# Block attention and a capacity-limited mixture of experts with shared experts

A Trainium2 kernel in raw Bass, and a series of changes to it. Each change is traced through the code, then its result is given.

The kernel normalises `x`, attends within blocks of 64 rows, adds and normalises again, then sends each token to two of sixteen experts with at most `CAP` tokens each. The five engine queues run separate programs, and counted semaphores order every hand-over between them. The vector queue finds each expert's cut-off by a radix search over the logits, with the tensor queue totalling the counts, while the shared experts run in the gaps. The experts in use then run in loops bounded by a run-time count `n`: the gpsimd queue gathers rows from `htab` and scatters weighted results to `ytab`, with four slots (`AHEAD`) in rotation. At the end the tensor queue adds `y`, loaded back from `ytab`, to the shared results in PSUM, and a last norm and residual give the output.

## The inputs

The reference program's inputs, by name, type and shape:

~~~text
L0_attn_x: float32 [4, 512, 128]
L0_ffn_gate_w: float32 [128, 16]
L0_ffn_gate_b: float32 [16]
L0_ffn_ew1: float32 [16, 128, 256]
L0_ffn_ew3: float32 [16, 128, 256]
L0_ffn_ew2: float32 [16, 256, 128]
L0_ffn_sw1: float32 [2, 128, 256]
L0_ffn_sw3: float32 [2, 128, 256]
L0_ffn_sw2: float32 [2, 256, 128]
~~~

## The kernel

This version passes the check below.

~~~python
from contextlib import ExitStack
import concourse.bass as bass
import numpy as np
from concourse import mybir
B, T, D, E, H, S = 4, 512, 128, 16, 256, 2
N = B * T
NT = N // 128
CAP = 320
CH = 8
CW = N // CH
HB = H // 128
SLOT_ROWS = (128, 128, 64)
HW = 132
EPS = 1e-5
UNASSIGNED = -1.0e38
ROUNDS = 8
SU = S * HB
ZEROED = 64
AHEAD = 4
START = 4
C_ID, C_BLOCK, C_BEFORE, C_DELTA = 0, 128, 256, 384
C_IOTA = 512
C_CAND = C_IOTA + 384
C_STEP = C_CAND + 3 * (2 * ROUNDS + 1)
C_EIX = C_STEP + 2 * ROUNDS
C_PLACE = C_EIX + E
C_SPREAD = C_PLACE + 1
C_SLOT = C_SPREAD + E
C_GBASE = C_SLOT + 3
C_CBASE = C_GBASE + 1
C_PAD = C_CBASE + 1
C_ALL = C_PAD + HW
def constants():
    c = np.zeros((128, C_ALL), np.float32)
    p = np.arange(128)
    c[:, C_ID:C_ID + 128] = np.eye(128)
    same = p[:, None] // CH == p[None, :] // CH
    c[:, C_BLOCK:C_BLOCK + 128] = same
    c[:, C_BEFORE:C_BEFORE + 128] = same & (p[:, None] < p[None, :])
    c[:, C_DELTA:C_DELTA + 128] = np.eye(128) - np.eye(128, k=1)
    c[:, C_IOTA:C_IOTA + 384] = np.arange(384)
    for k in range(2 * ROUNDS):
        step = 4 ** (ROUNDS - 1 - k % ROUNDS) * (65536 if k < ROUNDS else 1)
        c[:, C_CAND + 3 * k:C_CAND + 3 * k + 3] = step * np.arange(1, 4)
        c[:, C_STEP + k] = step
    c[:, C_EIX:C_EIX + E] = np.arange(E)
    c[:, C_PLACE] = p // CH + 1
    c[:, C_SPREAD:C_SPREAD + E] = p[:, None] == CH * np.arange(E)
    for k in range(3):
        c[:, C_SLOT + k] = p + 128 * k
    c[:, C_GBASE] = CAP * (p // CH)
    c[:, C_CBASE] = CW * (p % CH)
    c[:, C_PAD + D] = -1.0
    return c
def build(nc, x, gate_w, gate_b, ew1, ew3, ew2, sw1, sw3, sw2, consts, out):
    f32, bf16, f16, i32 = mybir.dt.float32, mybir.dt.bfloat16, mybir.dt.float16, mybir.dt.int32
    ALU, ACT, AX = mybir.AluOpType, mybir.ActivationFunctionType, mybir.AxisListType.X
    v, s_, g_ = nc.vector, nc.scalar, nc.gpsimd
    ctx = ExitStack()
    with ctx:
        def sb(name, shape, dt=f32):
            return ctx.enter_context(nc.sbuf_tensor(name, shape, dt))
        def sem(name):
            return ctx.enter_context(nc.semaphore(name))
        htab = nc.dram_tensor("htab", [N + 1, HW], f32).ap()
        ytab = nc.dram_tensor("ytab", [2 * N, D], f32).ap()
        def tiled(ap):
            v = ap.rearrange("(a q rp r2) d -> r2 rp q a d", q=64, rp=2, r2=2)
            return [[v[r2][rp] for rp in range(2)] for r2 in range(2)]
        def tiles(buf):
            v = buf[:, :, :].rearrange("p (a rp) d -> p rp a d", rp=2)
            return [[v[64 * r2:64 * r2 + 64, rp] for rp in range(2)] for r2 in range(2)]
        def move(eng, dst, src, done):
            for r2 in range(2):
                for rp in range(2):
                    eng.dma_start(dst[r2][rp], src[r2][rp]).then_inc(done, 16)
        cst = sb("cst", [128, C_ALL])
        xs_in = sb("x_in", [128, NT, D])
        xn = sb("xn", [128, NT, D + 2])
        xnT = sb("xnT", [128, NT, 128])
        P = sb("P", [128, NT, 128])
        x1 = sb("x1", [128, NT, D])
        h = sb("h", [128, NT, HW])
        hT = sb("hT", [128, NT * 128])
        ones = sb("ones", [128, 2])
        zeros = sb("zeros", [128, 512])
        bn = [sb(f"bn{k}", [128, NT, 6]) for k in range(4)]
        mv = [sb(f"mv{k}", [128, NT, 2]) for k in range(4)]
        var = [sb(f"var{k}", [128, NT]) for k in range(4)]
        rstd = [sb(f"rstd{k}", [128, NT]) for k in range(4)]
        nmean = [sb(f"nmean{k}", [128, NT]) for k in range(4)]
        shift = [sb(f"shift{k}", [128, NT]) for k in range(4)]
        lsum = sb("lsum", [128, NT])
        lsq = sb("lsq", [128, NT])
        half = sb("half", [128, 4])
        lg = sb("lg", [128, NT, E])
        mx = sb("mx", [128, NT])
        ex = sb("ex", [128, NT, E])
        sc = sb("sc", [128, NT, E])
        inv = sb("inv", [128, NT])
        top = sb("top", [128, NT, 8])
        pick = sb("pick", [128, NT, 8], mybir.dt.uint32)
        oh1 = sb("oh1", [128, NT, E])
        oh2 = sb("oh2", [128, NT, E])
        asg = sb("asg", [128, NT, E], bf16)
        bias = sb("bias", [128, E])
        gw = sb("gw", [128, E])
        wmP = sb("wmP", [128, 2, E, CH])
        onesb = sb("onesb", [128, 128], bf16)
        blockb = sb("blockb", [128, 128], bf16)
        beforef = cst[:, C_BEFORE:C_BEFORE + 128]
        deltah = sb("deltah", [128, 128], f16)
        ident = cst[:, C_ID:C_ID + 128]
        act = sb("act", [128, E])
        rank = sb("rank", [128, E])
        used = sb("used", [128, E])
        at_place = sb("at_place", [128, E])
        lval = sb("lval", [128, 1])
        lspread = sb("lspread", [128, E], bf16)
        elist = sb("elist", [128, E])
        e320 = sb("e320", [128, E + 1])
        elist_i = sb("elist_i", [128, E + 1], i32)
        K = sb("K", [128, CW])
        m32 = sb("m32", [128, CW], i32)
        s32 = sb("s32", [128, CW], i32)
        part = sb("part", [128, 2, CW], i32)
        hi = sb("hi", [128, CW])
        lo = sb("lo", [128, CW])
        key2 = sb("key2", [128, CW])
        assigned = sb("assigned", [128, CW])
        junk = sb("junk", [128, 3, CW])
        above = sb("above", [128, CW])
        base = sb("base", [128, 1])
        cand = sb("cand", [128, 3])
        nextc = sb("nextc", [128, 3])
        cnt = sb("cnt", [128, 3], bf16)
        dec3 = sb("dec3", [128, 3])
        dec = sb("dec", [128, 1])
        tot = sb("tot", [128, 2])
        ties = sb("ties", [128, CW])
        aboves = sb("aboves", [128, CW])
        tied = sb("tied", [128, CW])
        rem = sb("rem", [128, 1])
        offs = sb("offs", [128, 2])
        off = sb("off", [128, 1])
        gstart = sb("gstart", [128, 1])
        R = sb("R", [128, CW + 1], f16)
        Dl = sb("Dl", [128, CW + 1], f16)
        w1s = sb("w1s", [128, S, H])
        w3s = sb("w3s", [128, S, H])
        w2s = sb("w2s", [128, S * HB, D])
        w2m = sb("w2m", [128, S * HB, D])
        sil = sb("sil", [128, 2, 512])
        upc = sb("upc", [128, 2, 512])
        gu = sb("gu", [128, 4 * SU, 512])
        ge = sb("ge", [128, 2, 384], f16)
        tokf = sb("tokf", [128, 3 * (E + AHEAD)])
        idx = sb("idx", [128, AHEAD, 3], i32)
        ne1 = sb("ne1", [128, AHEAD, 3])
        dst = sb("dst", [128, AHEAD, 3], i32)
        wdiff = sb("wdiff", [128, AHEAD, 3])
        wslot = sb("wslot", [128, AHEAD, 3])
        xg = sb("xg", [128, AHEAD, 3, HW])
        w1e = sb("w1e", [128, AHEAD, H])
        w3e = sb("w3e", [128, AHEAD, H])
        w2e = sb("w2e", [128, AHEAD, HB, D])
        xgT = sb("xgT", [128, 2, CAP])
        sile = sb("sile", [128, HB, CAP])
        gue = sb("gue", [128, HB, CAP])
        ye = sb("ye", [128, 2, 3, D])
        y = sb("y", [128, 2 * NT, D])
        total = sb("total", [128, NT, D])
        res = xs_in
        bank = [ctx.enter_context(nc.psum_tensor(f"bank{i}", [128, 512], f32)) for i in range(8)]
        P_BANK = ((0, 1, 2), (3, 5, 6))
        G_BANK, U_BANK = (1, 2), (3, 5)
        SG_BANK, SU_BANK = (0, 1), (3, 5)
        SUM_BANK = (4, 0, 7, 1)
        def group(b, last=False):
            return slice(8 * (b % 2) + b // 2, 8 * (b % 2) + 8, 2) if last else slice(4 * b, 4 * b + 4)
        def group_tiles(b, last=False):
            return range(NT)[group(b, last)]
        def attended_pair(t):
            return bank[4 + (t // 2) % 4][:, 0:2 * (D + 2)].rearrange("p (t d) -> p t d", t=2)
        def attended(t):
            return attended_pair(t)[:, t % 2, :]
        def of_slot(ap, j):
            return ap[:, bass.ds(j, 1)]
        def load_tiles(eng, buf, src, half_, done):
            a = CH // 2 * half_
            for r2 in range(2):
                for rp in range(2):
                    eng.dma_start(tiles(buf)[r2][rp][:, a:a + CH // 2], tiled(src)[r2][rp][:, a:a + CH // 2]).then_inc(done, 16)
        s_id, s_const, s_w, s_bias = sem("identity_loaded"), sem("constants_loaded"), sem("weights_loaded"), sem("bias_loaded")
        s_x = [sem("x_first_half_loaded"), sem("x_second_half_loaded")]
        s_zero, s_pad, s_hw = sem("zeros_set"), sem("pad_row_written"), sem("htab_written")
        s_half, s_set, s_cc = sem("half_set"), sem("fills_set"), sem("constants_cast")
        s_var = [sem(f"var{k}_ready") for k in range(4)]
        s_r = [sem(f"rstd{k}_ready") for k in range(4)]
        s_xn, s_xt, s_xtc = sem("xn_ready"), sem("x_transposed"), sem("xT_copied")
        s_sc, s_ex, s_pv, s_a2 = sem("scores_ready"), sem("probs_ready"), sem("attn_ready"), sem("attn_normed")
        s_h, s_ht, s_htc, s_lg = sem("h_ready"), sem("h_transposed"), sem("hT_copied"), sem("logits_ready")
        s_lmx, s_gex = sem("logits_centred"), sem("gate_exp_ready")
        s_h1 = sem("choices_in_h")
        s_asg, s_nct = sem("assigned_ready"), sem("expert_counts_ready")
        s_lval, s_spread, s_list = sem("list_values_ready"), sem("list_spread"), sem("list_ready")
        s_wm, s_kt = sem("masked_logits_ready"), sem("expert_major_ready")
        s_cnt, s_tot = sem("counts_ready"), sem("totals_ready")
        s_up, s_sil, s_gu, s_w2m = sem("shared_up_done"), sem("shared_silu_done"), sem("shared_gu_done"), sem("mean_w2_ready")
        s_eq, s_eqt, s_R, s_D, s_Dc = (sem("ties_counted"), sem("tie_totals"), sem("rows_ready"), sem("differences_ready"),
                                       sem("differences_copied"))
        s_ge, s_G, s_tok = sem("slots_compared"), sem("prefix_rows_ready"), sem("tokens_of_slots")
        s_wl = [sem(f"expert_weights{k}_loaded") for k in range(AHEAD)]
        s_gat = [sem(f"rows{k}_gathered") for k in range(AHEAD)]
        s_sct = [sem("rows_scattered_even"), sem("rows_scattered_odd")]
        s_idx, s_dst = sem("index_copied"), sem("destinations_ready")
        s_gt, s_gtc = sem("gathered_transposed"), sem("gathered_T_copied")
        s_eu, s_es, s_eg, s_ed, s_yc = (sem("expert_up_done"), sem("expert_silu_done"), sem("expert_gu_done"),
                                        sem("expert_down_done"), sem("expert_out_copied"))
        s_yl = [sem("y_group0_loaded"), sem("y_group1_loaded"), sem("y_groups23_loaded")]
        s_sum = sem("result_summed")
        s_n4, s_fin, s_out = sem("result_normed"), sem("result_ready"), sem("out_written")
        s_v, s_dv = sem("vector_step"), sem("vector_end_step")
        counts_from_start = (s_sil, s_gu, s_gt, s_dst, s_yc, s_gtc, s_eg, s_ed, s_tok, s_G)
        def places(eng, n, body):
            with eng.Fori(0, E - AHEAD + 1, AHEAD) as i:
                with eng.If(i < n):
                    for k in range(AHEAD):
                        with eng.If(i + k < n):
                            body(i + k, k)
        def loaded(j, k):
            return 48 // AHEAD * (j - k) + 48
        def scattered(eng, n):
            eng.wait_ge(s_sct[0], 48 * ((n + 1) // 2) + ZEROED)
            eng.wait_ge(s_sct[1], 48 * (n // 2) + ZEROED)
        def load_results(eng, r2):
            for g in range(2):
                for c in range(2):
                    a = CH * c + 4 * g
                    eng.dma_start(tiles(y)[r2][0][:, a:a + 4], tiled(ytab[:, :])[r2][0][:, a:a + 4]).then_inc(s_yl[g], 16)
            eng.dma_start(tiles(y)[r2][1], tiled(ytab[:, :])[r2][1]).then_inc(s_yl[2], 16)
        def in_use(eng):
            return eng.value_load(elist_i[0:1, E:E + 1], min_val=2, max_val=E)
        block = ctx.enter_context(nc.Block())
        @block.sync
        def _(sp):
            for s in counts_from_start:
                sp.sem_inc(s, START)
            load_tiles(sp, xs_in, x, 0, s_x[0])
            load_tiles(sp, xs_in, x, 1, s_x[1])
            sp.dma_start(cst[:, 128:C_ALL], consts[:, 128:C_ALL]).then_inc(s_const, 16)
            sp.dma_start(gw[:], gate_w).then_inc(s_w, 16)
            sp.dma_start(w1s[:], sw1.rearrange("s d h -> d s h")).then_inc(s_w, 16)
            sp.dma_start(w3s[:], sw3.rearrange("s d h -> d s h")).then_inc(s_w, 16)
            sp.dma_start(w2s[:], sw2.rearrange("s (k p) d -> p (s k) d", p=128)).then_inc(s_w, 16)
            sp.dma_start(bias[:], gate_b.rearrange("(o e) -> o e", o=1).broadcast_to([128, E])).then_inc(s_bias, 16)
            sp.wait_ge(s_const, 16)
            sp.dma_start(htab[N:N + 1, :], cst[0:1, C_PAD:C_PAD + HW]).then_inc(s_pad, 16)
            sp.wait_ge(s_h1, 1)
            move(sp, tiled(htab[0:N, :]), tiles(h), s_hw)
            sp.wait_ge(s_list, 1)
            n = in_use(sp)
            def load_weights(j, k):
                e = sp.value_load(elist_i[0:1, bass.ds(j, 1)], min_val=0, max_val=E - 1)
                sp.wait_ge(s_ed, j + 1 - AHEAD + START)
                sp.dma_start(w1e[:, k], ew1[bass.ds(e, 1)].rearrange("o d h -> d (o h)")).then_inc(s_wl[k], 16)
                sp.dma_start(w3e[:, k], ew3[bass.ds(e, 1)].rearrange("o d h -> d (o h)")).then_inc(s_wl[k], 16)
                sp.dma_start(w2e[:, k], ew2[bass.ds(e, 1)].rearrange("o (k p) d -> p (o k) d", p=128)).then_inc(s_wl[k], 16)
            places(sp, n, load_weights)
            scattered(sp, n)
            load_results(sp, 0)
            for g in range(B):
                sp.wait_ge(s_fin, g + 1)
                t0 = group(g, True).start
                for r2 in range(2):
                    sp.dma_start(tiled(out)[r2][g // 2][:, t0 // 2:t0 // 2 + 4],
                                 tiles(res)[r2][g // 2][:, t0 // 2:t0 // 2 + 4]).then_inc(s_out, 16)
            sp.wait_ge(s_out, 128)
        @block.gpsimd
        def _(pool):
            pool.memset(half[:], -0.5).then_inc(s_half, 1)
            pool.memset(zeros[:], 0.0).then_inc(s_zero, 1)
            pool.wait_ge(s_half, 1)
            def normalise(k, b):
                q = group(b, k == 3)
                pool.wait_ge(s_var[k], b + 1)
                g_.tensor_tensor(rstd[k][:, q], var[k][:, q], half[:], ALU.pow).then_inc(s_r[k], 1)
                pool.wait_ge(s_r[k], 2 * b + 1)
                g_.tensor_tensor(shift[k][:, q], nmean[k][:, q], rstd[k][:, q], ALU.mult).then_inc(s_r[k], 1)
            for b in range(B):
                normalise(0, b)
                if b == 0:
                    g_.memset(xn[:, :, D:D + 2], 1.0)
                    g_.memset(P[:], 0.0).then_inc(s_set, 1)
            pool.wait_ge(s_zero, 1)
            for k in range(8):
                pool.dma_start(ytab[N // 4 * k:N // 4 * (k + 1), :].rearrange("(p r) d -> p (r d)", p=128),
                               zeros[:, :]).then_inc(s_sct[k % 2], 16)
            for b in range(B + 1):
                if b < B:
                    normalise(1, b)
                if b == 0:
                    pool.wait_ge(s_const, 16)
                    g_.tensor_copy(blockb[:], cst[:, C_BLOCK:C_BLOCK + 128])
                    g_.tensor_copy(deltah[:], cst[:, C_DELTA:C_DELTA + 128]).then_inc(s_cc, 1)
                    g_.memset(onesb[:], 1.0)
                    g_.memset(ones[:], 1.0)
                    g_.memset(xg[:], 0.0).then_inc(s_set, 1)
                if b:
                    normalise(2, b - 1)
            with pool.Fori(0, 4) as c:
                for k in range(SU):
                    pool.wait_ge(s_sil, c * SU + k + 1 + START)
                    g_.tensor_tensor(gu[:, bass.ds(c * SU + k, 1), :].rearrange("p o n -> p (o n)"), sil[:, k % 2], upc[:, k % 2],
                                     ALU.mult).then_inc(s_gu, 1)
            pool.wait_ge(s_sct[1], ZEROED)
            pool.wait_ge(s_pad, 16)
            pool.wait_ge(s_list, 1)
            n = in_use(pool)
            last_token, last_result = pool.to_reg(N), pool.to_reg(2 * N - 1)
            def gather(j, k):
                pool.wait_ge(s_gt, j + 1 - AHEAD + START)
                pool.wait_ge(s_dst, j + 1 - AHEAD + START)
                pool.wait_ge(s_tok, j + 1 + START)
                g_.tensor_copy(idx[:, k], tokf[:, bass.ds(3 * j, 3)]).then_inc(s_idx, 1)
                pool.wait_ge(s_hw, 64)
                pool.wait_ge(s_idx, j + 1)
                for m, rows in enumerate(SLOT_ROWS):
                    g_.indirect_dma_start(
                        out=xg[0:rows, k, m, :], out_offset=None, in_=htab[:, :],
                        in_offset=bass.IndirectOffsetOnAxis(ap=idx[0:rows, k, m:m + 1], axis=0),
                        bounds_check=last_token, oob_is_err=False).then_inc(s_gat[k], 16)
            def scatter(j, k):
                this = pool.compute_val(j + 1 + START)
                pool.wait_ge(s_sct[0], ZEROED)
                pool.wait_ge(s_dst, this)
                pool.wait_ge(s_yc, this)
                for m, rows in enumerate(SLOT_ROWS):
                    g_.indirect_dma_start(
                        out=ytab[:, :], out_offset=bass.IndirectOffsetOnAxis(ap=dst[0:rows, k, m:m + 1], axis=0),
                        in_=ye[0:rows, k % 2, m, :], in_offset=None,
                        bounds_check=last_result, oob_is_err=False).then_inc(s_sct[k % 2], 16)
            gather(0, 0), gather(1, 1)
            for k in range(2, AHEAD):
                with pool.If(n > k):
                    gather(k, k)
            with pool.Fori(0, E - AHEAD + 1, AHEAD) as i:
                with pool.If(i < n):
                    for k in range(AHEAD):
                        with pool.If(i + k < n):
                            scatter(i + k, k)
                        with pool.If(i + k + AHEAD < n):
                            gather(i + k + AHEAD, k)
            for b in range(B):
                normalise(3, b)
        @block.scalar
        def _(ac):
            ac.dma_start(cst[:, 0:128], consts[:, 0:128]).then_inc(s_id, 16)
            def norm(k, t, dst_, src):
                return s_.activation(dst_, src, ACT.Identity, bias=shift[k][:, t:t + 1], scale=rstd[k][:, t:t + 1])
            def norm_x(b):
                ac.wait_ge(s_r[0], 2 * b + 2)
                for t in range(4 * b, 4 * b + 4):
                    last = norm(0, t, xn[:, t, 0:D], xs_in[:, t, :])
                last.then_inc(s_xn, 1)
            def copy_xT(b):
                ac.wait_ge(s_xt, b + 1)
                s_.activation(xnT[:, 4 * b:4 * b + 4, :], bank[b % 2][:, :], ACT.Identity).then_inc(s_xtc, 1)
            def exponentials(b):
                ac.wait_ge(s_sc, b + 1)
                ac.wait_ge(s_set, 1)
                sc4 = bank[2 + b % 2][:, :].rearrange("p (t k) -> p t k", t=4)
                for r2 in range(2):
                    q = slice(64 * r2, 64 * r2 + 64)
                    s_.activation(P[q, 4 * b:4 * b + 4, q], sc4[q, :, q], ACT.Exp, scale=float(D) ** -0.5).then_inc(s_ex, 1)
            def norm_attention(b):
                ac.wait_ge(s_r[1], 2 * b + 2)
                for t in range(4 * b, 4 * b + 4):
                    last = norm(1, t, x1[:, t, :], attended(t)[:, 0:D])
                last.then_inc(s_a2, 1)
            def norm_h(b):
                ac.wait_ge(s_r[2], 2 * b + 2)
                for t in range(4 * b, 4 * b + 4):
                    last = norm(2, t, h[:, t, 0:D], x1[:, t, :])
                last.then_inc(s_h, 1)
            def copy_hT(b):
                ac.wait_ge(s_ht, b + 1)
                s_.activation(hT[:, 512 * b:512 * b + 512], bank[b % 2][:, :], ACT.Identity).then_inc(s_htc, 1)
            norm_x(0), norm_x(1)
            copy_xT(0), norm_x(2), copy_xT(1), norm_x(3), exponentials(0)
            copy_xT(2), exponentials(1), norm_attention(0)
            copy_xT(3), exponentials(2), norm_attention(1)
            exponentials(3), norm_h(0), norm_attention(2), copy_hT(0), norm_h(1), norm_attention(3), copy_hT(1)
            norm_h(2), copy_hT(2), norm_h(3), copy_hT(3)
            ac.wait_ge(s_lmx, 1)
            s_.activation(ex[:], sc[:], ACT.Exp).then_inc(s_gex, 1)
            s_.preload_act_table(ACT.Silu)
            ac.wait_ge(s_w, 64)
            s_.activation(w2m[:], w2s[:], ACT.Identity, scale=1.0 / S).then_inc(s_w2m, 1)
            with ac.Fori(0, 4) as c:
                for k in range(SU):
                    ac.wait_ge(s_up, c * SU + k + 1)
                    ac.wait_ge(s_gu, c * SU + k - 1 + START)
                    s_.activation(sil[:, k % 2], bank[SG_BANK[k % 2]][:], ACT.Silu)
                    s_.activation(upc[:, k % 2], bank[SU_BANK[k % 2]][:], ACT.Identity).then_inc(s_sil, 1)
            n = in_use(ac)
            def copy_gathered(j, k):
                ac.wait_ge(s_gt, j + 1 + START)
                s_.activation(xgT[:, k % 2], bank[0][:, 0:CAP], ACT.Identity).then_inc(s_gtc, 1)
            def hidden(j, k):
                for hb in range(HB):
                    ac.wait_ge(s_eu, 2 * j + hb + 1)
                    s_.activation(sile[:, hb], bank[G_BANK[hb]][:, 0:CAP], ACT.Silu).then_inc(s_es, 1)
            def weigh(j, k):
                ac.wait_ge(s_ed, j + 1 + START)
                ac.wait_ge(s_sct[k % 2], 24 * (j - k % 2) + ZEROED)
                ac.wait_ge(s_dst, j + 1 + START)
                for m, rows in enumerate(SLOT_ROWS):
                    last = s_.activation(ye[0:rows, k % 2, m], bank[6][0:rows, 128 * m:128 * m + 128], ACT.Identity,
                                         scale=wslot[0:rows, k, m:m + 1])
                last.then_inc(s_yc, 1)
            copy_gathered(0, 0)
            with ac.Fori(0, E - AHEAD + 1, AHEAD) as i:
                with ac.If(i < n):
                    for k in range(AHEAD):
                        with ac.If(i + k < n):
                            hidden(i + k, k)
                        with ac.If(i + k + 1 < n):
                            copy_gathered(i + k + 1, (k + 1) % AHEAD)
                        with ac.If(i + k < n):
                            weigh(i + k, k)
            scattered(ac, n)
            load_results(ac, 1)
            for b in range(B):
                ac.wait_ge(s_r[3], 2 * b + 2)
                for i, t in enumerate(group_tiles(b, True)):
                    last = norm(3, t, total[:, t, :], bank[SUM_BANK[b]][:, 128 * i:128 * i + 128])
                last.then_inc(s_n4, 1)
        @block.vector
        def _(dv):
            done = [0]
            def link(ins):
                done[0] += 1
                ins.then_inc(s_v, 1)
                dv.wait_ge(s_v, done[0])
            ended = [0]
            def end_link(ins):
                ended[0] += 1
                ins.then_inc(s_dv, 1)
                dv.wait_ge(s_dv, ended[0])
            def stats(k, b, src):
                for i, t in enumerate(group_tiles(b, k == 3)):
                    last = v.bn_stats(bn[k][:, t, :], src(i, t))
                wait = end_link if k == 3 else link
                wait(last)
                for t in group_tiles(b, k == 3):
                    last = v.bn_aggr(mv[k][:, t, :], bn[k][:, t, :])
                wait(last)
                q = group(b, k == 3)
                v.tensor_scalar(nmean[k][:, q], mv[k][:, q, 0], -1.0, None, ALU.mult)
                if k != 1:
                    v.tensor_scalar(var[k][:, q], mv[k][:, q, 1], EPS, None, ALU.add).then_inc(s_var[k], 1)
            def bc(ap):
                return ap[:, :].rearrange("p (t o) -> p t o", o=1).broadcast_to([128, NT, E])
            def be(ap):
                return ap.rearrange("p (o e) -> p o e", o=1).broadcast_to([128, NT, E])
            for b in range(B):
                dv.wait_ge(s_x[b // 2], 64)
                stats(0, b, lambda i, t: xs_in[:, t, :])
            for b in range(B + 1):
                if b < B:
                    q = slice(4 * b, 4 * b + 4)
                    dv.wait_ge(s_pv, b + 1)
                    for t in (4 * b, 4 * b + 2):
                        v.tensor_copy(lsum[:, t:t + 2], attended_pair(t)[:, :, D])
                    stats(1, b, lambda i, t: attended(t)[:, 0:D])
                    link(v.scalar_tensor_tensor(lsq[:, q], lsum[:, q], EPS * 16, lsum[:, q], ALU.mult, ALU.mult))
                    v.tensor_tensor(var[1][:, q], lsq[:, q], mv[1][:, q, 1], ALU.add).then_inc(s_var[1], 1)
                if b:
                    q = slice(4 * b - 4, 4 * b)
                    dv.wait_ge(s_a2, b)
                    link(v.tensor_tensor(x1[:, q, :], x1[:, q, :], xs_in[:, q, :], ALU.add))
                    stats(2, b - 1, lambda i, t: x1[:, t, :])
            logits = bank[2][:, 0:256].rearrange("p (t e) -> p t e", e=E)
            dv.wait_ge(s_lg, 1)
            link(v.tensor_reduce(mx[:], logits, AX, ALU.max))
            v.tensor_tensor(sc[:], logits, bc(mx), ALU.subtract).then_inc(s_lmx, 1)
            v.tensor_copy(lg[:], logits)
            dv.wait_ge(s_gex, 1)
            link(v.tensor_reduce(mx[:], ex[:], AX, ALU.add))
            link(v.reciprocal(inv[:], mx[:]))
            link(v.tensor_tensor(sc[:], ex[:], bc(inv), ALU.mult))
            dv.wait_ge(s_bias, 16)
            link(v.tensor_tensor(sc[:], sc[:], be(bias[:]), ALU.add))
            for t in range(NT):
                last = v.max(top[:, t, :], sc[:, t, :])
            link(last)
            for t in range(NT):
                last = v.max_index(pick[:, t, :], top[:, t, :], sc[:, t, :])
            link(last)
            dv.wait_ge(s_const, 16)
            eix = be(cst[:, C_EIX:C_EIX + E])
            v.tensor_tensor(oh1[:], eix, pick[:, :, 0:1].broadcast_to([128, NT, E]), ALU.is_equal)
            link(v.tensor_tensor(oh2[:], eix, pick[:, :, 1:2].broadcast_to([128, NT, E]), ALU.is_equal))
            link(v.scalar_tensor_tensor(asg[:], oh1[:], -0.5, oh2[:], ALU.add, ALU.add))
            for rp in range(2):
                last = v.scalar_tensor_tensor(wmP[:, rp, :, :].rearrange("p e c -> p c e"), asg[:, rp::2, :], -2 * UNASSIGNED,
                                              lg[:, rp::2, :], ALU.mult, ALU.min)
            last.then_inc(s_wm, 1)
            v.tensor_tensor(oh1[:], oh1[:], lg[:], ALU.mult)
            link(v.tensor_tensor(oh2[:], oh2[:], lg[:], ALU.mult))
            v.tensor_reduce(h[:, :, D + 1], oh1[:], AX, ALU.add)
            v.tensor_reduce(h[:, :, D + 2], oh2[:], AX, ALU.add)
            v.memset(h[:, :, D + 3], 0.0)
            v.tensor_copy(h[:, :, D], pick[:, :, 0]).then_inc(s_h1, 1)
            dv.wait_ge(s_kt, 1)
            by_token = "p (q rp r2) -> p rp r2 q"
            kt = bank[7][:, 0:CW]
            v.tensor_scalar(K[:, :].rearrange(by_token, rp=2, r2=2), kt.rearrange("p (rp r2 q) -> p rp r2 q", rp=2, r2=2),
                            0.0, None, ALU.add)
            v.memset(base[:], -2147483648.0)
            link(v.tensor_scalar(cand[:], cst[:, C_CAND:C_CAND + 3], -2147483648.0, None, ALU.add))
            link(v.tensor_scalar(m32[:], K[:, :].bitcast(i32), 31, 2147483647, ALU.arith_shift_right, ALU.bitwise_and))
            link(v.tensor_tensor(s32[:], K[:, :].bitcast(i32), m32[:], ALU.bitwise_xor))
            link(v.tensor_scalar(part[:, 0], s32[:], -65536, None, ALU.bitwise_and))
            v.tensor_scalar(part[:, 1], s32[:], 65535, None, ALU.bitwise_and)
            link(v.tensor_copy(hi[:], part[:, 0]))
            start = done[0]
            per_round, between = 4, 6
            def search(half_, key, i, k):
                nth = half_ * ROUNDS + i * 4 + k
                steps = start + nth * per_round + half_ * between
                for m in range(3):
                    last = v.tensor_scalar(junk[:, m], key[:], cand[:, m:m + 1], None, ALU.is_ge, ALU.add,
                                           accum_out=cnt[:, m:m + 1])
                last.then_inc(s_cnt, 1)
                dv.wait_ge(s_v, steps)
                v.tensor_scalar(nextc[:], cst[:, bass.ds(C_CAND + 3 * nth + 3, 3)], base[:, 0:1], None,
                                ALU.add).then_inc(s_v, 1)
                dv.wait_ge(s_tot, nth + 1)
                v.tensor_scalar(dec3[:], bank[6][:, 0:3], float(CAP), None, ALU.is_ge, ALU.add,
                                accum_out=dec[:, 0:1]).then_inc(s_v, 1)
                dv.wait_ge(s_v, steps + 2)
                v.scalar_tensor_tensor(cand[:], dec[:, 0:1].broadcast_to([128, 3]), cst[:, bass.ds(C_STEP + nth, 1)],
                                       nextc[:], ALU.mult, ALU.add).then_inc(s_v, 1)
                v.scalar_tensor_tensor(base[:], dec[:], cst[:, bass.ds(C_STEP + nth, 1)], base[:],
                                       ALU.mult, ALU.add).then_inc(s_v, 1)
                dv.wait_ge(s_v, steps + 3)
            with dv.Fori(0, 2) as i:
                for k in range(4):
                    search(0, hi, i, k)
            done[0] += ROUNDS * per_round
            link(v.tensor_scalar(act[:], bank[6][:, 256:256 + E], 0.5 - N / 2, None, ALU.is_gt))
            v.tensor_tensor(used[:], act[:], cst[:, C_EIX:C_EIX + E], ALU.mult)
            link(v.tensor_tensor_scan(rank[:], ones[:, 0:1].broadcast_to([128, E]), act[:], 0.0, ALU.mult, ALU.add))
            link(v.scalar_tensor_tensor(at_place[:], rank[:], cst[:, C_PLACE:C_PLACE + 1], used[:], ALU.is_equal, ALU.mult,
                                        accum_out=lval[:, 0:1]))
            v.tensor_scalar(lspread[:], cst[:, C_SPREAD:C_SPREAD + E], lval[:, 0:1], None, ALU.mult).then_inc(s_lval, 1)
            link(v.tensor_copy(lo[:], part[:, 1]))
            link(v.scalar_tensor_tensor(key2[:], hi[:], base[:, 0:1], lo[:], ALU.subtract, ALU.add))
            v.tensor_copy(cand[:], cst[:, C_CAND + 3 * ROUNDS:C_CAND + 3 * ROUNDS + 3])
            link(v.memset(base[:], 0.0))
            v.tensor_scalar(assigned[:], K[:], UNASSIGNED / 2, None, ALU.is_gt)
            v.tensor_copy(R[:, CW:CW + 1], cst[:, C_CBASE:C_CBASE + 1])
            v.tensor_copy(elist_i[:, E:E + 1], rank[:, E - 1:E])
            dv.wait_ge(s_spread, 1)
            v.tensor_scalar(e320[:, 0:E], bank[6][:, 272:272 + E], float(CAP), None, ALU.mult)
            v.tensor_copy(elist[:], bank[6][:, 272:272 + E])
            v.tensor_copy(elist_i[:, 0:E], bank[6][:, 272:272 + E]).then_inc(s_list, 1)
            assert done[0] == start + ROUNDS * per_round + between, done[0] - start - ROUNDS * per_round
            with dv.Fori(0, 2) as i:
                for k in range(4):
                    search(1, key2, i, k)
            done[0] += ROUNDS * per_round
            dv.wait_ge(s_v, done[0])
            v.tensor_scalar(above[:], key2[:], base[:, 0:1], None, ALU.is_gt, ALU.add, accum_out=tot[:, 0:1])
            v.scalar_tensor_tensor(ties[:], key2[:], base[:, 0:1], assigned[:], ALU.is_equal, ALU.mult,
                                   accum_out=tot[:, 1:2]).then_inc(s_eq, 1)
            dv.wait_ge(s_eq, 1)
            one = ones[:, 0:1].broadcast_to([128, CW])
            v.tensor_tensor_scan(aboves[:], one, above[:], 0.0, ALU.mult, ALU.add)
            link(v.tensor_tensor_scan(tied[:], one, ties[:], 0.0, ALU.mult, ALU.add))
            dv.wait_ge(s_eqt, 1)
            v.tensor_scalar(rem[:], bank[6][:, 0:1], -1.0, float(CAP), ALU.mult, ALU.add)
            link(v.tensor_copy(offs[:], bank[6][:, 2:4]))
            v.tensor_scalar(off[:], offs[:, 1:2], rem[:, 0:1], offs[:, 0:1], ALU.min, ALU.add)
            link(v.tensor_scalar(tied[:], tied[:], offs[:, 1:2], rem[:, 0:1], ALU.add, ALU.min))
            v.scalar_tensor_tensor(R[:, 0:CW], aboves[:], offs[:, 0:1], tied[:], ALU.add, ALU.add).then_inc(s_R, 1)
            link(v.tensor_tensor(gstart[:], off[:], cst[:, C_GBASE:C_GBASE + 1], ALU.add))
            dv.wait_ge(s_list, 1)
            n = in_use(dv)
            def compare(j, k):
                dv.wait_ge(s_G, j - 1 + START)
                v.tensor_scalar(ge[:, k], cst[:, C_IOTA:C_IOTA + 384], of_slot(e320, j), gstart[:, 0:1],
                                ALU.add, ALU.is_ge).then_inc(s_ge, 1)
            def tokens(j, k):
                dv.wait_ge(s_G, j + 1 + START)
                dv.wait_ge(s_tok, j + START)
                for m in range(3):
                    prefix = bank[P_BANK[k][m]]
                    last = v.tensor_scalar(junk[:, m], prefix[:, 0:CW], cst[:, C_SLOT + m:C_SLOT + m + 1],
                                           prefix[:, CW:CW + 1], ALU.is_le, ALU.add,
                                           accum_out=tokf[:, bass.ds(3 * j + m, 1)])
                last.then_inc(s_tok, 1)
            compare(0, 0)
            dv.wait_ge(s_D, 1)
            v.tensor_copy(Dl[:], bank[5][:, 0:CW + 1]).then_inc(s_Dc, 1)
            with dv.Fori(0, E - 1, 2) as i:
                with dv.If(i < n):
                    for k in range(2):
                        with dv.If(i + k + 1 < n):
                            compare(i + k + 1, 1 - k)
                        with dv.If(i + k < n):
                            tokens(i + k, k)
            steps = done[0]
            def expert(j, k):
                dv.wait_ge(s_gat[k], loaded(j, k))
                v.tensor_scalar(ne1[:, k], xg[:, k, :, D], of_slot(elist, j), None, ALU.not_equal)
                v.tensor_tensor(wdiff[:, k], xg[:, k, :, D + 2], xg[:, k, :, D + 1], ALU.subtract).then_inc(s_v, 3)
                dv.wait_ge(s_v, steps + 6 * j + 3)
                v.tensor_tensor(wdiff[:, k], wdiff[:, k], ne1[:, k], ALU.mult).then_inc(s_v, 3)
                dv.wait_ge(s_v, steps + 6 * j + 6)
                dv.wait_ge(s_yc, j + 1 - AHEAD + START)
                v.tensor_tensor(wslot[:, k], wdiff[:, k], xg[:, k, :, D + 1], ALU.add)
                dv.wait_ge(s_sct[k % 2], 24 * (j - k % 2) + 48 - 24 * AHEAD + ZEROED)
                dv.wait_ge(s_tok, n + START)
                v.scalar_tensor_tensor(dst[:, k], ne1[:, k], float(N), tokf[:, bass.ds(3 * j, 3)],
                                       ALU.mult, ALU.add).then_inc(s_dst, 1)
                for hb in range(HB):
                    dv.wait_ge(s_es, 2 * j + hb + 1)
                    v.tensor_tensor(gue[:, hb], sile[:, hb], bank[U_BANK[hb]][:, 0:CAP], ALU.mult).then_inc(s_eg, 1)
            places(dv, n, expert)
            for b in range(B + 1):
                if b < B:
                    dv.wait_ge(s_sum, b + 1)
                    stats(3, b, lambda i, t: bank[SUM_BANK[b]][:, 128 * i:128 * i + 128])
                if b:
                    q = group(b - 1, True)
                    dv.wait_ge(s_n4, b)
                    v.tensor_tensor(res[:, q, :], total[:, q, :], x1[:, q, :], ALU.add).then_inc(s_fin, 1)
        @block.tensor
        def _(pe):
            t_ = nc.tensor
            def transpose_x(b):
                pe.wait_ge(s_xn, b + 1)
                if b == 0:
                    pe.wait_ge(s_id, 16)
                else:
                    pe.wait_ge(s_xtc, max(b - 1, 1)) if b >= 2 else None
                for t in range(4):
                    last = t_.transpose(bank[b % 2][:, 128 * t:128 * t + 128], xn[:, 4 * b + t, 0:D], ident)
                last.then_inc(s_xt, 1)
            def scores(b):
                pe.wait_ge(s_xtc, b + 1)
                if b >= 2:
                    pe.wait_ge(s_ex, 2 * (b - 1))
                for t in range(4):
                    xt = xnT[:, 4 * b + t, :]
                    last = t_.matmul(bank[2 + b % 2][:, 128 * t:128 * t + 128], xt, xt, start=True, stop=True)
                last.then_inc(s_sc, 1)
            def attend(b):
                pe.wait_ge(s_ex, 2 * (b + 1))
                if b >= 2:
                    pe.wait_ge(s_a2, b - 1)
                for t in range(4 * b, 4 * b + 4):
                    last = t_.matmul(attended(t), P[:, t, :], xn[:, t, :], start=True, stop=True)
                last.then_inc(s_pv, 1)
            def transpose_h(b):
                pe.wait_ge(s_h, b + 1)
                pe.wait_ge(s_htc, b - 1) if b >= 2 else pe.wait_ge(s_xtc, b + 3)
                for t in range(4):
                    last = t_.transpose(bank[b % 2][:, 128 * t:128 * t + 128], h[:, 4 * b + t, 0:D], ident)
                last.then_inc(s_ht, 1)
            def gate(b):
                pe.wait_ge(s_htc, b + 1)
                for t in range(4 * b, 4 * b + 4):
                    last = t_.matmul(bank[2][:, E * t:E * t + E], hT[:, 128 * t:128 * t + 128], gw[:],
                                     start=True, stop=True)
                return last
            transpose_x(0), transpose_x(1), scores(0), transpose_x(2), scores(1)
            attend(0), transpose_x(3), scores(2), attend(1), scores(3), attend(2)
            pe.wait_ge(s_w, 64)
            transpose_h(0), attend(3), transpose_h(1), gate(0), transpose_h(2), gate(1), transpose_h(3), gate(2)
            gate(3).then_inc(s_lg, 1)
            def up(c, k):
                sh, hb = k // HB, k % HB
                xt = hT[:, bass.ds(c * 512, 512)]
                pe.wait_ge(s_sil, c * SU + k - 1 + START)
                t_.matmul(bank[SG_BANK[k % 2]][:], w1s[:, sh, 128 * hb:128 * hb + 128], xt, start=True, stop=True)
                t_.matmul(bank[SU_BANK[k % 2]][:], w3s[:, sh, 128 * hb:128 * hb + 128], xt,
                          start=True, stop=True).then_inc(s_up, 1)
            def totals(nth):
                pe.wait_ge(s_cnt, nth + 1)
                t_.matmul(bank[6][:, 0:3], blockb[:], cnt[:], start=True, stop=True).then_inc(s_tot, 1)
            def down(g, i):
                t = group_tiles(g, True)[i]
                for k in range(SU):
                    t_.matmul(bank[SUM_BANK[g]][:, 128 * i:128 * i + 128],
                              gu[:, SU * (t // 4) + k, 128 * (t % 4):128 * (t % 4) + 128],
                              w2m[:, k, :], start=i == 0 and k == 0, stop=False)
            for k in range(SU):
                up(0, k)
            pe.wait_ge(s_wm, 1)
            for rp in range(2):
                last = t_.transpose(bank[7][:, 128 * rp:128 * rp + 128],
                                    wmP[:, rp, :, :].rearrange("p e c -> p (e c)"), ident)
            last.then_inc(s_kt, 1)
            pe.wait_ge(s_set, 2)
            for t in range(NT):
                last = t_.matmul(bank[6][:, 256:256 + E], onesb[:], asg[:, t, :], start=t == 0, stop=t == NT - 1)
            last.then_inc(s_nct, 1)
            def rounds(i):
                for k in range(SU):
                    up(i + 1, k)
                    totals(4 * i + k)
            with pe.Fori(0, 2) as i:
                rounds(i)
            pe.wait_ge(s_lval, 1)
            t_.matmul(bank[6][:, 272:272 + E], onesb[:], lspread[:], start=True, stop=True).then_inc(s_spread, 1)
            rounds(2)
            pe.wait_ge(s_gu, 2 * SU + START)
            pe.wait_ge(s_w2m, 1)
            for t in range(4):
                down(0, t), down(2, t)
                totals(12 + t)
            block_ = cst[:, C_BLOCK:C_BLOCK + 128]
            pe.wait_ge(s_eq, 1)
            t_.matmul(bank[6][:, 0:2], block_, tot[:], start=True, stop=True)
            t_.matmul(bank[6][:, 2:4], beforef, tot[:], start=True, stop=True).then_inc(s_eqt, 1)
            pe.wait_ge(s_sil, 4 * SU + START)
            pe.wait_ge(s_R, 1)
            t_.matmul(bank[5][:, 0:CW + 1], deltah[:], R[:], start=True, stop=True).then_inc(s_D, 1)
            n = in_use(pe)
            pe.wait_ge(s_Dc, 1)
            def prefixes(j, k):
                pe.wait_ge(s_ge, j + 1)
                pe.wait_ge(s_tok, j - 1 + START)
                for m in range(3):
                    last = t_.matmul(bank[P_BANK[k % 2][m]][:, 0:CW + 1], ge[:, k % 2, 128 * m:128 * m + 128], Dl[:],
                                     start=True, stop=True)
                last.then_inc(s_G, 1)
            places(pe, n, prefixes)
            def transpose_gathered(j, k):
                pe.wait_ge(s_gat[k], loaded(j, k))
                pe.wait_ge(s_gtc, j + START)
                for m, rows in enumerate(SLOT_ROWS):
                    last = t_.transpose(bank[0][:, 128 * m:128 * m + rows], xg[0:rows, k, m, 0:D],
                                        ident[0:rows, 0:rows])
                last.then_inc(s_gt, 1)
            def expert_up(j, k):
                pe.wait_ge(s_wl[k], loaded(j, k))
                pe.wait_ge(s_gtc, j + 1 + START)
                pe.wait_ge(s_eg, 2 * j + START)
                for hb in range(HB):
                    t_.matmul(bank[G_BANK[hb]][:, 0:CAP], w1e[:, k, 128 * hb:128 * hb + 128], xgT[:, k % 2], start=True, stop=True)
                    t_.matmul(bank[U_BANK[hb]][:, 0:CAP], w3e[:, k, 128 * hb:128 * hb + 128], xgT[:, k % 2],
                              start=True, stop=True).then_inc(s_eu, 1)
            def expert_down(j, k):
                pe.wait_ge(s_eg, 2 * j + 2 + START)
                pe.wait_ge(s_yc, j + START)
                for m, rows in enumerate(SLOT_ROWS):
                    for hb in range(HB):
                        last = t_.matmul(bank[6][0:rows, 128 * m:128 * m + 128], gue[:, hb, 128 * m:128 * m + rows],
                                         w2e[:, k, hb, :], start=hb == 0, stop=hb == HB - 1)
                last.then_inc(s_ed, 1)
            pe.wait_ge(s_tok, n + START)
            transpose_gathered(0, 0)
            with pe.Fori(0, E - AHEAD + 1, AHEAD) as i:
                with pe.If(i < n):
                    for k in range(AHEAD):
                        with pe.If(i + k < n):
                            expert_up(i + k, k)
                        with pe.If(i + k + 1 < n):
                            transpose_gathered(i + k + 1, (k + 1) % AHEAD)
                        with pe.If(i + k < n):
                            expert_down(i + k, k)
            pe.wait_ge(s_gu, 4 * SU + START)
            pe.wait_ge(s_eg, 2 * n + START)
            for g in (1, 3):
                for i in range(4):
                    down(g, i)
            for g in range(B):
                pe.wait_ge(s_yl[min(g, 2)], (64, 64, 32, 32)[g])
                for i, t in enumerate(group_tiles(g, True)):
                    for c in range(2):
                        last = t_.matmul(bank[SUM_BANK[g]][:, 128 * i:128 * i + 128], ident, y[:, c * NT + t, :],
                                         start=False, stop=i == 3 and c == 1)
                last.then_inc(s_sum, 1)
_INS = ["L0_attn_x", "L0_ffn_gate_w", "L0_ffn_gate_b", "L0_ffn_ew1", "L0_ffn_ew3", "L0_ffn_ew2",
        "L0_ffn_sw1", "L0_ffn_sw3", "L0_ffn_sw2"]
def kernel(**inputs):
    import numpy as _np
    import concourse.bacc as _bacc
    from concourse import mybir as _mybir
    from concourse.bass_utils import run_bass_kernel_spmd as _run
    nc = _bacc.Bacc("TRN2", target_bir_lowering=False, num_devices=1)
    arrays, args = {}, []
    for name in _INS:
        a = _np.ascontiguousarray(inputs[name])
        if name == "L0_attn_x":
            a = a.reshape(N, D)
        arrays[f"in_{name}"] = a
        args.append(nc.dram_tensor(f"in_{name}", a.shape, _mybir.dt.from_np(a.dtype), kind="ExternalInput").ap())
    arrays["in_constants"] = constants()
    args.append(nc.dram_tensor("in_constants", (128, C_ALL), _mybir.dt.float32, kind="ExternalInput").ap())
    args.append(nc.dram_tensor("out_0", (N, D), _mybir.dt.float32, kind="ExternalOutput").ap())
    build(nc, *args)
    r = _run(nc, [arrays], core_ids=[0])
    return r.results[0]["out_0"].reshape(B, T, D)
~~~

## The check

Each version is built for the chip and then run in the instruction-level simulator with its race detector on. The run must end, and the outputs must be finite and agree with the reference within bounds. A version can fail by a data race (a PSUM bank conflict among them), a semaphore race, a deadlock, NaN or inf, wrong values, a read of memory that it has not written, or a refusal by the build. The simulator fills memory that was never written with NaN and refuses most reads of bytes that still belong to an earlier tile.

## Change 1, to the kernel above

~~~diff
--- before.py
+++ after.py
@@ -443,19 +443,13 @@
                 done[0] += 1
                 ins.then_inc(s_v, 1)
                 dv.wait_ge(s_v, done[0])
-            ended = [0]
-            def end_link(ins):
-                ended[0] += 1
-                ins.then_inc(s_dv, 1)
-                dv.wait_ge(s_dv, ended[0])
             def stats(k, b, src):
                 for i, t in enumerate(group_tiles(b, k == 3)):
                     last = v.bn_stats(bn[k][:, t, :], src(i, t))
-                wait = end_link if k == 3 else link
-                wait(last)
+                link(last)
                 for t in group_tiles(b, k == 3):
                     last = v.bn_aggr(mv[k][:, t, :], bn[k][:, t, :])
-                wait(last)
+                link(last)
                 q = group(b, k == 3)
                 v.tensor_scalar(nmean[k][:, q], mv[k][:, q, 0], -1.0, None, ALU.mult)
                 if k != 1:
~~~

The change removes `end_link`, so that `stats` with `k == 3` waits through `link` on `s_v`, like the other three norms. Two things are to be checked: whether each `link` wait in `stats(3, ...)` can pass only after its own instruction has completed, given the increments `expert` makes to `s_v`, and whether `done[0]` still matches the counts from which `search` and `expert` derive `steps`.

`done[0]` grows by 1 for each `link` and by `ROUNDS * per_round` for each search, and stands at 121 at `steps = done[0]`. After that, `expert` raises `s_v` by 3 twice for each expert in use, and `done[0]` does not count it. `in_use` gives `n` of at least 2, so `s_v` holds 121 + 6n, at least 133, when `places(dv, n, expert)` ends.

`stats(3, 0, ...)` then issues four `bn_stats`, and `link(last)` waits for 122. That count was passed long before, so the wait holds nothing back. The eight `link` calls of the four groups ask for 122 to 129, all below 133. The first `bn_aggr` therefore reads `bn[3]` with nothing ordering it after the `bn_stats` that writes it. Next, `nmean[3]` reads `mv[3]` directly behind its writer, and the Trainium skill's VectorE page says the flush between instructions does not make such a read safe.

`start` (47) and `steps` (121) are taken before any `stats(3, ...)` is built, so the waits of `search` and `expert` keep their values. The break is the unordered read of `bn[3]`.

Verdict: it fails with a data race.

Result: the version failed with a data race.

~~~text
RaceCondition: Single-core race (core 0)
READ(bn3) without proper synchronization with prior op WRITE(bn3) which is DVE instruction #388, but this READ is only synchronized with DVE instructions through #387.
Prior Instruction I-1922 : DVE BNStats wait:S[result_summed]>=1 out=[dt.float32@bn3_set:[[96, 128], [1, 6]]] in=[dt.float32@bank4_set:[[512, 128], [1, 128]]] 
Current Instruction I-1927 : DVE BNStatsAggregate wait:S[vector_step]>=122 out=[dt.float32@mv3_set:[[32, 128], [1, 2]]] in=[dt.float32@bn3_set:[[96, 128], [1, 6]]] 
~~~

## Change 2, to the kernel above

~~~diff
--- before.py
+++ after.py
@@ -386,12 +386,10 @@
             def copy_hT(b):
                 ac.wait_ge(s_ht, b + 1)
                 s_.activation(hT[:, 512 * b:512 * b + 512], bank[b % 2][:, :], ACT.Identity).then_inc(s_htc, 1)
-            norm_x(0), norm_x(1)
-            copy_xT(0), norm_x(2), copy_xT(1), norm_x(3), exponentials(0)
-            copy_xT(2), exponentials(1), norm_attention(0)
-            copy_xT(3), exponentials(2), norm_attention(1)
-            exponentials(3), norm_h(0), norm_attention(2), copy_hT(0), norm_h(1), norm_attention(3), copy_hT(1)
-            norm_h(2), copy_hT(2), norm_h(3), copy_hT(3)
+            norm_x(0), norm_x(1), copy_xT(0), copy_xT(1), exponentials(0), copy_xT(2), exponentials(1)
+            copy_xT(3), exponentials(2), exponentials(3)
+            for b in range(B):
+                norm_h(b), copy_hT(b)
             ac.wait_ge(s_lmx, 1)
             s_.activation(ex[:], sc[:], ACT.Exp).then_inc(s_gex, 1)
             s_.preload_act_table(ACT.Silu)
@@ -432,7 +430,7 @@
             scattered(ac, n)
             load_results(ac, 1)
             for b in range(B):
-                ac.wait_ge(s_r[3], 2 * b + 2)
+                ac.wait_ge(s_r[3], 3 * b + 3)
                 for i, t in enumerate(group_tiles(b, True)):
                     last = norm(3, t, total[:, t, :], bank[SUM_BANK[b]][:, 128 * i:128 * i + 128])
                 last.then_inc(s_n4, 1)
@@ -457,8 +455,8 @@
                     last = v.bn_aggr(mv[k][:, t, :], bn[k][:, t, :])
                 wait(last)
                 q = group(b, k == 3)
-                v.tensor_scalar(nmean[k][:, q], mv[k][:, q, 0], -1.0, None, ALU.mult)
                 if k != 1:
+                    v.tensor_scalar(nmean[k][:, q], mv[k][:, q, 0], -1.0, None, ALU.mult)
                     v.tensor_scalar(var[k][:, q], mv[k][:, q, 1], EPS, None, ALU.add).then_inc(s_var[k], 1)
             def bc(ap):
                 return ap[:, :].rearrange("p (t o) -> p t o", o=1).broadcast_to([128, NT, E])
~~~

The change drops `norm_x(2)`, `norm_x(3)` and every `norm_attention` call from the scalar queue, raises its `s_r[3]` wait to `3 * b + 3`, and skips `nmean[1]` in `stats`. Two things are to be checked: whether `s_xn` and `s_a2` still reach every count the tensor and vector queues await, and whether `normalise(3, b)` raises `s_r[3]` to `3 * b + 3` for each `b`.

Only `norm_x` raises `s_xn`, once per call, and the new scalar queue calls just `norm_x(0), norm_x(1)`, so `s_xn` stops at 2. The tensor queue runs `transpose_x(0), transpose_x(1), scores(0), transpose_x(2)`, and the last of these waits for `s_xn` of 3. It parks there, ahead of `scores(1)` and `attend(0)`. The scalar queue passes `exponentials(0)` and parks in `copy_xT(2)`, which needs `s_xt` of 3 while only two `transpose_x` calls have run. Without `attend(0)`, `s_pv` stays 0, so the vector queue parks at `dv.wait_ge(s_pv, b + 1)`. `s_var[1]` then stays 0 and `normalise(1, 0)` parks the gpsimd queue. No remaining line can raise `s_xn`.

`s_a2` has no writer left either, but its waits in `attend(2)`, `attend(3)` and on the vector queue lie behind those parked lines.

`normalise(3, b)` raises `s_r[3]` by 2 per group, 8 in all, while the scalar waits ask for 3, 6, 9 and 12; 9 is out of reach. `normalise(1, b)` would also multiply an unwritten `nmean[1]`. Both lie later than the `s_xn` wait, which deadlocks the kernel first.

Verdict: it deadlocks.

Result: the version deadlocked.

~~~text
DeadlockException: Deadlock detected!
simulate(): machine quiescent with 30 timeline(s) still parked — deadlock:
  core 0 I-1003: parked on SemWait { wait: SyncWait { sync_type: semaphore, id: 125, ant_name: Some("attn_ready"), wait_mode: sem_ge_imm, wait_value: Some(1), wait_reg: None }, receive_overhead_ns: 7 }
  core 0 I-1004: parked on DeviceAcquire { device: Engine { engine: DVE, component: WAIT_STAGE }, role: OTHER, parts: DeviceParts { mask: 65535, mode: 0 } }
  core 0 I-1005: parked on DeviceAcquire { device: Engine { engine: DVE, component: WAIT_STAGE }, role: OTHER, parts: DeviceParts { mask: 65535, mode: 0 } }
  core 0 I-1006: parked on DeviceAcquire { device: Engine { engine: DVE, component: WAIT_STAGE }, role: OTHER, parts: DeviceParts { mask: 65535, mode: 0 } }
[cut]
~~~

## Change 3, to the kernel above

~~~diff
--- before.py
+++ after.py
@@ -781,10 +781,9 @@
                     down(g, i)
             for g in range(B):
                 pe.wait_ge(s_yl[min(g, 2)], (64, 64, 32, 32)[g])
-                for i, t in enumerate(group_tiles(g, True)):
-                    for c in range(2):
-                        last = t_.matmul(bank[SUM_BANK[g]][:, 128 * i:128 * i + 128], ident, y[:, c * NT + t, :],
-                                         start=False, stop=i == 3 and c == 1)
+                for c in range(2):
+                    first_ = c * NT + group(g, True).start
+                    last = t_.matmul(bank[SUM_BANK[g]][:], ident, y[:, first_:first_ + 7:2, :], start=False, stop=c == 1)
                 last.then_inc(s_sum, 1)
 _INS = ["L0_attn_x", "L0_ffn_gate_w", "L0_ffn_gate_b", "L0_ffn_ew1", "L0_ffn_ew3", "L0_ffn_ew2",
         "L0_ffn_sw1", "L0_ffn_sw3", "L0_ffn_sw2"]
~~~

The change replaces the eight 128-column identity matmuls that add `y` into each `SUM_BANK` bank with two 512-column ones, one per `c`. Two things are to be checked: whether `y[:, first_:first_ + 7:2, :]` names the tiles of `group_tiles(g, True)` in the column order `down` used, and whether each full-bank matmul with `start=False` accumulates onto the sums `down` left in all 512 columns.

`group(g, True).start` is 0, 8, 1 and 9 for the four groups. `first_:first_ + 7:2` takes four tiles two apart; the highest case, g = 3 with c = 1, is 25, 27, 29, 31 of 32. Within one `c` these are `group_tiles(g, True)` in order, so tile i meets columns `128 * i` onward, where `down(g, i)` wrote. Four times 128 is 512 fp32 columns, one bank. The `s_yl` waits still stand ahead: 64 covers four loads of 16, both `c` of group 0 or 1, and 32 covers the two loads of all odd tiles.

`down` sets `start` only at `i == 0 and k == 0`. By the Trainium skill's PSUM page this clears the written-bits of the whole bank, and a matmul without it overwrites where a bit is clear and adds where it is set. After the 16 matmuls of `down`, all 512 columns are set on all 128 partitions, so both new matmuls add everywhere. Banks 4 and 7 are in no expert-phase bank list, and banks 0 and 1 are filled just before. Matmuls complete in program order, so `s_sum` follows both additions.

Verdict: it passes the check.

Result: the version passed the check.

## Change 4, to the kernel above

~~~diff
--- before.py
+++ after.py
@@ -721,16 +721,19 @@
             pe.wait_ge(s_gu, 2 * SU + START)
             pe.wait_ge(s_w2m, 1)
             for t in range(4):
-                down(0, t), down(2, t)
+                down(0, t)
                 totals(12 + t)
             block_ = cst[:, C_BLOCK:C_BLOCK + 128]
+            down(2, 0)
             pe.wait_ge(s_eq, 1)
             t_.matmul(bank[6][:, 0:2], block_, tot[:], start=True, stop=True)
             t_.matmul(bank[6][:, 2:4], beforef, tot[:], start=True, stop=True).then_inc(s_eqt, 1)
+            down(2, 1), down(2, 2)
+            n = in_use(pe)
             pe.wait_ge(s_sil, 4 * SU + START)
             pe.wait_ge(s_R, 1)
             t_.matmul(bank[5][:, 0:CW + 1], deltah[:], R[:], start=True, stop=True).then_inc(s_D, 1)
-            n = in_use(pe)
+            down(2, 3)
             pe.wait_ge(s_Dc, 1)
             def prefixes(j, k):
                 pe.wait_ge(s_ge, j + 1)
~~~

The change spreads the four `down(2, i)` calls over later points of the tensor queue and moves `in_use(pe)` ahead of the `s_sil` and `s_R` waits. Two things are to be checked: whether `elist_i` is written before `in_use(pe)` reads it at its new place, and whether every `down(2, i)` finds its `gu` blocks ready and `bank[7]` free, with the `start` matmul still first.

`elist_i[:, E:E + 1]`, whose first row `in_use` loads, is written once, by the vector queue before `dv.wait_ge(s_spread, 1)`. Ahead of the new `in_use(pe)` the tensor queue passes `pe.wait_ge(s_eq, 1)`, raised by the `ties` instruction. Between the write and `ties`, the FIFO vector queue runs eight `search(1, ...)` rounds of seven instructions. `ties` is a later compute instruction of the same queue as the write, so its increment of `s_eq`, which fires at completion, covers the write too. The entry is in place.

`group(2, True)` names tiles 1, 3, 5 and 7, so `down(2, i)` reads `gu` blocks 0 to 7. `pe.wait_ge(s_gu, 2 * SU + START)`, 12 with 4 preset, covers those eight and stands ahead of all four calls, as does the `s_w2m` wait.

`bank[7]` last held `kt`, copied to `K` before the first `s_cnt`, and `totals(15)` has awaited 16 of those. `down(2, 0)` comes first with the `start` matmul. Matmuls complete in program order, and the `start=True` ones in between clear only banks 6 and 5. The moved calls contain no wait, and `s_D` is raised before `down(2, 3)`.

Verdict: it passes the check.

Result: the version passed the check.
